# A change to a kernel

A Trainium2 kernel in Tile for eight cores. Each change is traced through the code before it is run; then its result is given, and at the end why.

## The inputs

From the reference program:

~~~python
kernel_name = 'mk_adaln_ffn_d1_seqx_r4_ec64cc'
~~~

The reference program's inputs, by name, type and shape, before any split over the cores:

~~~text
x: bfloat16 [64, 64, 1024]
cond_128: bfloat16 [64, 128]
fside_S_0: bfloat16 [64]
L0_cond_weight: bfloat16 [64, 16, 9]
L0_cond_c_weight: bfloat16 [64, 128]
L0_ffn_gate_w: bfloat16 [1025, 3]
L0_ffn_gate_b: bfloat16 [3]
L0_ffn_w1: bfloat16 [3, 1024, 1024]
L0_ffn_b1: bfloat16 [3, 1024]
L0_ffn_w2: bfloat16 [3, 1024, 1024]
L0_ffn_b2: bfloat16 [3, 1024]
~~~

## The kernel

This version passes the check below. Lines that stand in the diff are not repeated here, as marked.

~~~python
import ml_dtypes
import numpy as np
# ... lines 3 to 9 stand in the diff
F32 = mybir.dt.float32
ALU = mybir.AluOpType
ACT = mybir.ActivationFunctionType
AX = mybir.AxisListType
def input_shard_spec():
# ... lines 15 to 34 stand in the diff
    ph = lambda q: logical_to_physical_core_id(q, arm.node_id_4, trn_type="TRN2")
    return lg % 8, ph(lg), lambda r: ph(lg - lg % 8 + r)
def kernel(tc, ins, outs):
    nc = tc.nc
    x, cond, cbias = ins["x"], ins["cond_128"], ins["fside_S_0"]
    cw, ccw = ins["L0_cond_weight"], ins["L0_cond_c_weight"]
    gw, gb = ins["L0_ffn_gate_w"], ins["L0_ffn_gate_b"]
    w1, b1, w2, b2 = ins["L0_ffn_w1"], ins["L0_ffn_b1"], ins["L0_ffn_w2"], ins["L0_ffn_b2"]
    out = outs[0]
    const_d = nc.inline_tensor(consts(), name="const_c")
    V = nc.vector
    OK = "the indices are computed in range"
    def load_regs(ap, eng, hi):
        return nc.values_load_multi_w_load_instructions(ap, engines=[eng], min_val=0, max_val=hi, skip_runtime_bounds_check_because=OK)[1]
    man = tc.manual_schedule()
    man.__enter__()
    with tc.sbuf_pool(name="cst", bufs=1) as cst, tc.sbuf_pool(name="wk", bufs=2) as wk:
        w1p_cm = tc.sbuf_pool(name="w1p", bufs=1)
# ... lines 53 to 59 stand in the diff
        warm = cst.tile([128, 512], BF, name="warm")
        V.memset(warm[:], 0.0)
        ones = cst.tile([128, 1], F32, name="ones")
        V.memset(ones[:], 1.0)
        V.memset(xp[:, :, 0:4], 0.0)
        V.memset(xp[:, :, 1028:1040], 0.0)
        hush = cst.tile([128, 2], F32, name="hush")
        nc.scalar.activation(hush[:, 0:1], ones[:], ACT.Exp)
        for p in range(4):
            nc.sync.dma_start(out=xp[:, p, 4:1028], in_=x[2 * p:2 * p + 2].rearrange("n c l -> (n c) l"))
        ccn = cst.tile([64, 128], BF, name="ccn")
# ... lines 71 to 97 stand in the diff
            ps0 = pa.tile([128, 4, 512], F32, name="ps0", tag="ps")
            def heat(n):
# ... lines 100 to 109 stand in the diff
            for k in range(9):
                for r in range(4):
                    ps = su[32 * r:32 * r + 32, 0, 64 * k:64 * k + 64] if k < 8 else su[32 * r:32 * r + 32, 1, 0:64]
                    nc.tensor.matmul(ps, wm[:, 8 - k].rearrange("o c i -> o (c i)"), ident[0:64, 0:64], start=True, stop=True, skip_group_check=True, tile_position=(0, 32 * r))
            heat(4)
# ... lines 115 to 124 stand in the diff
                    s0, s1 = max(0, u - 8), min(7, u)
                    for r in range(4):
                        nc.tensor.matmul(
# ... lines 128 to 263 stand in the diff
            for e in range(3):
# ... lines 265 to 304 stand in the diff
            V.tensor_tensor(out=lg[:], in0=lg[:], in1=bc3(mx[:]), op=ALU.subtract)
            nc.scalar.activation(E[:], lg[:], ACT.Exp)
            nc.scalar.activation(hush[:, 1:2], ones[:], ACT.Tanh)
        def gates_2():
            sc = cst.tile([128, 4, 8], F32, name="sc")
            c = lambda i: sc[:, :, i:i + 1]
            e = lambda i: E[:, :, i:i + 1]
            V.tensor_tensor(out=c(1), in0=e(0), in1=e(1), op=ALU.max)
            V.tensor_tensor(out=c(0), in0=e(0), in1=e(1), op=ALU.min)
            V.tensor_reduce(out=c(3), in_=E[:], op=ALU.add, axis=AX.X)
            V.tensor_tensor(out=c(2), in0=c(1), in1=e(2), op=ALU.min)
            V.tensor_tensor(out=c(4), in0=c(1), in1=e(2), op=ALU.max)
            V.reciprocal(c(3), c(3))
            V.tensor_tensor(out=c(5), in0=c(0), in1=c(2), op=ALU.max)
            V.tensor_tensor(out=sc[:, :, 4:6], in0=sc[:, :, 4:6], in1=c(3).to_broadcast([128, 4, 2]), op=ALU.mult)
# ... lines 320 to 369 stand in the diff
                c = C[:, p, k, e:e + 1]
# ... lines 371 to 377 stand in the diff
                    b = o()
                    V.tensor_tensor(out=b[:], in0=t[:], in1=a[:], op=ALU.add)
                else:
                    nc.scalar.activation(t[:], zb[:], ACT.Tanh if e == 0 else ACT.Gelu)
                    b = o()
                    if n:
                        V.scalar_tensor_tensor(out=b[:], in0=t[:], scalar=c, in1=a[:], op0=ALU.mult, op1=ALU.add)
                    else:
                        V.tensor_scalar(out=b[:], in0=t[:], scalar1=c, scalar2=None, op0=ALU.mult)
                a = b
            at[u] = a
        def l1_tr(u):
            hf, p, k = u
            tp = pz.tile([128, 4, 128], BF, name="tp")
            for j in range(4):
                nc.tensor.transpose(tp[:, j, :], at[u][:, 128 * j:128 * j + 128], ident[:])
            nc.scalar.copy(actT[p, k][:, 4 * hf:4 * hf + 4, :], tp[:])
        xbs = {}
        def xbias(p, exs=(0, 1, 2)):
            if 0 in exs:
# ... lines 398 to 412 stand in the diff
                l1_act(units[0])
            else:
                l1_bias(u)
# ... lines 416 to 486 stand in the diff
~~~

## The check

Each version is built for the chip and then run in the instruction-level simulator with its race detector on. The run must end, and the outputs must be finite and agree with the reference within bounds. A version can fail by a data race, a semaphore race, a deadlock, NaN or inf, wrong values, a read of memory that it has not written, or a refusal by the build. The simulator fills memory that was never written with NaN and refuses most reads of bytes that still belong to an earlier tile. Tile gives a tile its slot at its first write; tiles of one tag take their slots in the order in which the code first writes them, while other ready work may be reordered; a deadlock over slots is found when the kernel is built. The race detector takes semaphore waits and drains, with what follows from them, as order. Queue order serves between TensorE's matmuls and transposes, except in the row-tile case below; on another engine it does not order a compute instruction's write after an earlier compute instruction's read, whatever the distance. It also counts as data races, when nothing orders them, two engines on one PSUM bank and 32-partition quadrant, reads included; two matmuls from different row tiles of one tiling mode into one bank and quadrant; and two Pool instructions in which different Q7 cores both read or both write the same 16 partitions, the cores being counted from each operand's start partition. A wait on an engine's compute instruction covers its earlier compute instructions. Most reads of SBUF or PSUM bytes last written under another tensor's name are refused, padding included.

## Change 1, to the kernel above

~~~diff
--- before.py
+++ after.py
@@ -3,7 +3,6 @@
 from concourse import mybir, bass
 from concourse.libnrt import TRN2_NUM_CORES_PER_NODE as NODE, PhysicalAddress, get_dma_mask_from_physical, logical_to_physical_core_id
 from concourse.kernels.custom_comms.operand import DstId, remote_transfer
-from concourse.kernels.custom_comms.mesh import tile_mesh_allgather_device
 I32 = mybir.dt.int32
 ET = mybir.EngineType
 BF = mybir.dt.bfloat16
@@ -15,20 +14,16 @@
     ax = ("core_a", "core_b", "hbm")
     return {"x": (ax, None, None), "cond_128": (ax, None)}
 def consts():
-    c = np.zeros((128, 192), np.float32)
+    c = np.zeros((128, 160), np.float32)
     c[:, 0:128] = np.eye(128)
-    k = c[:, 128:]
-    k[:, 0:8] = np.arange(8)
-    k[:8, 8:16] = np.triu(np.ones((8, 8)), 1)
-    k[:, 16:24] = 1
-    k[:, 24:33] = [0, 0, 0, 2, 2, 2, 1, 1, 1]
-    k[:8, 33] = np.arange(8)
-    k[:, 34] = np.arange(128) % 64
-    k[:, 35:38] = np.arange(3)
-    k[:, 38:46] = [2, 2, 4, 4, 6, 6, 8, 8]
-    k[:, 46:50] = [1, 3, 5, 7]
-    k[:, 56] = np.arange(128) // 16 % 2 == 0
-    k[:, 57] = np.arange(128) // 16 % 2 == 1
+    k, q = c[:, 128:], np.arange(128)
+    k[:, 0] = q // 16 % 2 == 0
+    k[:, 1] = q // 16 % 2 == 1
+    k[:, 2] = (q % 32 >= 4) & (q % 32 < 8)
+    k[:, 3] = (q % 32 < 4) * 1.0 - k[:, 2]
+    k[:, 4:8] = (q % 32 < 8)[:, None] & (q[:, None] % 4 == np.arange(4))
+    k[:8, 8:16] = np.eye(8)
+    k[:, 16:22] = [2, 2, 2, 1, 1, 1]
     return c.astype(ml_dtypes.bfloat16)
 def cores(arm):
     lg = arm.logical % NODE
@@ -53,7 +48,7 @@
         w1p = w1p_cm.__enter__()
         wn = cst.tile([64, 16, 9], BF, name="wn")
         nc.sync.dma_start(out=wn[:], in_=cw[:, :, :])
-        cb = cst.tile([128, 192], BF, name="cb")
+        cb = cst.tile([128, 160], BF, name="cb")
         nc.sync.dma_start(out=cb[:], in_=const_d[:])
         ident = cb[:, 0:128]
         xp = cst.tile([128, 4, 1040], BF, name="xp", tag="xp")
@@ -71,27 +66,23 @@
         nc.gpsimd.dma_start(out=ccn[:], in_=ccw[:, :])
         cn = cst.tile([8, 128], BF, name="cn")
         nc.gpsimd.dma_start(out=cn[:], in_=cond[:, :])
-        biasb = cst.tile([128, 64], BF, name="biasb")
-        nc.gpsimd.dma_start(out=biasb[:], in_=cbias[:].unsqueeze(0).to_broadcast([128, 64]))
+        biasb = cst.tile([1, 64], BF, name="biasb")
+        nc.gpsimd.dma_start(out=biasb[:], in_=cbias[:].unsqueeze(0))
         gwm = cst.tile([128, 8, 3], BF, name="gwm")
         nc.gpsimd.dma_start(out=gwm[:], in_=gw[0:1024, :].rearrange("(m s) e -> m s e", s=8))
         gwl = cst.tile([128, 3], BF, name="gwl")
         nc.gpsimd.dma_start(out=gwl[:], in_=gw[1024:1025, :].to_broadcast([128, 3]))
         gbb = cst.tile([128, 3], BF, name="gbb")
         nc.gpsimd.dma_start(out=gbb[:], in_=gb[:].unsqueeze(0).to_broadcast([128, 3]))
-        W1 = []
-        for hf in range(2):
-            W1.append(w1p.tile([128, 3, 8, 512], BF, name=f"w1_{hf}"))
-            for e in range(3):
-                nc.sync.dma_start(out=W1[hf][:, e], in_=w1[e, :, 512 * hf:512 * hf + 512].rearrange("(m s) f -> m s f", s=8))
-            if hf == 0:
-                b1b = cst.tile([128, 3, 1024], BF, name="b1b")
-                nc.sync.dma_start(out=b1b[:], in_=b1[:, :].unsqueeze(0).to_broadcast([128, 3, 1024]))
-        hT = cst.tile([128, 8, 8, 64], BF, name="hT", tag="hT")
+        W1 = [w1p.tile([128, 3, 8, 512], BF, name=f"w1_{hf}") for hf in range(2)]
+        def load_w1(hf, e):
+            nc.sync.dma_start(out=W1[hf][:, e], in_=w1[e, :, 512 * hf:512 * hf + 512].rearrange("(m s) f -> m s f", s=8))
+        for e in range(3):
+            load_w1(0, e)
+        load_w1(1, 0)
+        hT = w1p.tile([128, 8, 8, 64], BF, name="hT")
         h0lo = cst.tile([128, 8, 8], BF, name="h0lo")
-        h0f = cst.tile([128, 8, 8], F32, name="h0f")
         A = cst.tile([128, 8, 2], F32, name="A")
-        ctxb = cst.tile([128, 8, 64], F32, name="ctxb")
         wr = cst.tile([128, 9, 64], BF, name="wr")
         with tc.psum_pool(name="pa", bufs=2) as pa:
             su = pa.tile([128, 4, 512], F32, name="su", tag="ps")
@@ -100,10 +91,10 @@
                 for _ in range(n):
                     nc.tensor.matmul(ps0[:, 3, :], warm[:, 0:128], warm[:], start=True, stop=True)
             wm = cst.tile([64, 9, 2, 16], BF, name="wm")
-            ck = cst.tile([128, 64], F32, name="ck")
-            V.tensor_copy(ck[:], cb[:, 128:192])
+            ck = cst.tile([128, 32], F32, name="ck")
+            V.tensor_copy(ck[:], cb[:, 128:160])
             for c in range(2):
-                V.tensor_scalar(out=wm[:, :, c, :], in0=wn[:].rearrange("o i k -> o k i"), scalar1=ck[0:64, 56 + c:57 + c], scalar2=None, op0=ALU.mult)
+                V.tensor_scalar(out=wm[:, :, c, :], in0=wn[:].rearrange("o i k -> o k i"), scalar1=ck[0:64, c:c + 1], scalar2=None, op0=ALU.mult)
             heat(8)
             nc.tensor.matmul(su[:, 2, 0:64], ccn[:], ident[0:64, 0:64], start=True, stop=True)
             nc.tensor.matmul(su[:, 2, 64:72], cn[:], ident[0:8, 0:8], start=True, stop=True)
@@ -115,10 +106,28 @@
             V.tensor_copy(wr[:, 0:5, :], su[:, 0, 0:320].rearrange("p (k c) -> p k c", c=64))
             nc.scalar.copy(wr[:, 5:8, :], su[:, 0, 320:512].rearrange("p (k c) -> p k c", c=64))
             nc.scalar.copy(wr[:, 8, :], su[:, 1, 0:64])
-            cwT = cst.tile([128, 72], BF, name="cwT")
-            V.tensor_copy(cwT[:], su[:, 2, 0:72])
-            cTb = cst.tile([128, 8, 128], BF, name="cTb", tag="at00")
-            V.tensor_copy(cTb[:], cwT[:, 64:72].unsqueeze(2).to_broadcast([128, 8, 128]))
+            ones32 = cst.tile([1, 32], BF, name="ones32")
+            V.memset(ones32[:], 1.0)
+            cTr = cst.tile([128, 2, 32], BF, name="cTr")
+            V.memset(cTr[:], 0.0)
+            cwT = cst.tile([128, 64], BF, name="cwT")
+            V.tensor_copy(cwT[:], su[:, 2, 0:64])
+            for g in range(2):
+                V.tensor_copy(cTr[:, :, 4 * g:4 * g + 4], su[:, 2, 64:72].rearrange("m (p i) -> m i p", i=2))
+            sel = cst.tile([128, 4, 128], BF, name="sel")
+            V.tensor_copy(sel[:], cb[:, 132:136].unsqueeze(2).to_broadcast([128, 4, 128]))
+            for r in range(4):
+                cx = su[32 * r:32 * r + 32, 3, 0:32]
+                co = slice(32 * (r % 2), 32 * (r % 2) + 32)
+                nc.tensor.matmul(cx, cTr[:, r // 2, :], cwT[:, co], start=True, stop=False, skip_group_check=True, tile_position=(0, 32 * r))
+                nc.tensor.matmul(cx, ones32[:], biasb[:, co], start=False, stop=True, skip_group_check=True, tile_position=(0, 32 * r))
+            chi = cst.tile([128, 32], BF, name="chi")
+            clo = cst.tile([128, 32], F32, name="clo")
+            ctx = cst.tile([128, 8, 32], BF, name="ctx")
+            V.tensor_copy(chi[:], su[:, 3, 0:32])
+            V.tensor_scalar(out=clo[:], in0=su[:, 3, 0:32], scalar1=ck[:, 2:3], scalar2=None, op0=ALU.mult)
+            V.scalar_tensor_tensor(out=ctx[:], in0=chi[:].unsqueeze(1).to_broadcast([128, 8, 32]), scalar=ck[:, 3:4],
+                                   in1=clo[:].unsqueeze(1).to_broadcast([128, 8, 32]), op0=ALU.mult, op1=ALU.add)
             for p in range(4):
                 ps = pa.tile([128, 4, 512], F32, name="ps") if p else ps0
                 for u in range(16):
@@ -128,136 +137,87 @@
                             ps[:, r, s0 * 32:(s1 + 1) * 32],
                             xp[32 * r:32 * r + 32, p, u:u + 1017:8],
                             wr[32 * r:32 * r + 32, 8 - u + s0:8 - u + s1 + 1, 32 * (r % 2):32 * (r % 2) + 32],
-                            start=(u == 0), stop=(u == 15), skip_group_check=True)
-                if p == 0:
-                    for n in range(8):
-                        nc.tensor.matmul(su[:, 3, 64 * n:64 * n + 64], cTb[:, n, :], cwT[:, 0:64], start=True, stop=True)
-                    V.tensor_tensor(out=ctxb[:], in0=su[:, 3, :].rearrange("p (n c) -> p n c", n=8), in1=biasb[:].unsqueeze(1).to_broadcast([128, 8, 64]), op=ALU.add)
-                nc.scalar.copy(h0f[:, 2 * p:2 * p + 2, :], ps[:, 0:4:2, 0:256:32])
+                            start=(u == 0), stop=False, skip_group_check=True)
+                for r in range(4):
+                    nc.tensor.matmul(ps[:, r, 0:256], sel[32 * r:32 * r + 32, p, :], ctx[32 * r:32 * r + 32].rearrange("j s c -> j (s c)"), start=False, stop=True, skip_group_check=True)
                 for n2 in range(2):
                     n = 2 * p + n2
-                    pv = ps[:, 2 * n2:2 * n2 + 2, 0:256].rearrange("p h (s c) -> p h s c", c=32)
-                    V.tensor_tensor(out=hT[:, :, n, :].rearrange("p s (h c) -> p h s c", h=2), in0=pv,
-                                    in1=ctxb[:, n, :].rearrange("p (h c) -> p h c", h=2).unsqueeze(2).to_broadcast([128, 2, 8, 32]), op=ALU.add)
+                    V.tensor_copy(hT[:, :, n, :].rearrange("p s (h c) -> p h s c", h=2), ps[:, 2 * n2:2 * n2 + 2, 0:256].rearrange("p h (s c) -> p h s c", c=32))
                     if n < 7:
                         junk = wk.tile([128, 8, 64], BF, name="junk", tag="t", bufs=3)
                         nc.scalar.activation(junk[:, :, 0:19], hT[:, :, n, 0:19], ACT.Abs, accum_out=A[:, n, 0:1])
                         nc.scalar.activation(junk[:, :, 19:64], hT[:, :, n, 19:64], ACT.Abs, accum_out=A[:, n, 1:2])
-            V.tensor_tensor(out=h0f[:], in0=h0f[:], in1=ctxb[:, :, 0:1].to_broadcast([128, 8, 8]), op=ALU.add)
-            V.tensor_tensor(out=h0lo[:], in0=h0f[:], in1=hT[:, :, :, 0].rearrange("p s n -> p n s"), op=ALU.subtract)
+                V.tensor_tensor(out=h0lo[:, 2 * p:2 * p + 2, :], in0=ps[:, 0:4:2, 0:256:32], in1=hT[:, :, 2 * p:2 * p + 2, 0].rearrange("p s n -> p n s"), op=ALU.subtract)
             V.tensor_reduce(out=A[:, 7, 0:1], in_=hT[:, :, 7, 0:19], op=ALU.add, axis=AX.XY, apply_absolute_value=True)
             V.tensor_reduce(out=A[:, 7, 1:2], in_=hT[:, :, 7, 19:64], op=ALU.add, axis=AX.XY, apply_absolute_value=True)
-        hs = cst.tile([128, 8, 8, 64], BF, name="hs")
-        info = cst.tile([8, 16], F32, name="info")
-        infb = cst.tile([8, 18], BF, name="infb")
-        ir = cst.tile([1, 3, 8], I32, name="ir")
-        ohx = cst.tile([8, 8, 64], BF, name="ohx")
-        with tc.psum_pool(name="pb", bufs=1) as pb:
-            g0 = pb.tile([8, 3], F32, name="g0")
+        pz_cm = tc.psum_pool(name="pz", bufs=2)
+        pz = pz_cm.__enter__()
+        gt = pz.tile([128, 512], F32, name="gt", bufs=1)
+        g0, gs, rows = gt[0:8, 0:3], gt[0:8, 8:10], gt[0:1, 16:32].rearrange("a (b k) -> a b k", k=2)
+        glog, ginf = gt[:, 32:44].rearrange("t (p e) -> t p e", p=4), gt[:, 64:104].rearrange("t (p e) -> t p e", p=4)
+        for s in range(8):
+            nc.tensor.matmul(g0, hT[:, s, :, 0], gwm[:, s, :], start=(s == 0), stop=False, skip_group_check=True)
+        for s in range(8):
+            nc.tensor.matmul(g0, h0lo[:, :, s], gwm[:, s, :], start=False, stop=(s == 7), skip_group_check=True)
+        for j in range(2):
+            nc.tensor.matmul(gs[:, j:j + 1], A[:, :, j], ones[:], start=True, stop=True, skip_group_check=True)
+        for p in range(4):
             for s in range(8):
-                nc.tensor.matmul(g0[:], hT[:, s, :, 0], gwm[:, s, :], start=(s == 0), stop=False)
-            for s in range(8):
-                nc.tensor.matmul(g0[:], h0lo[:, :, s], gwm[:, s, :], start=False, stop=(s == 7))
-            gs = pb.tile([8, 2], F32, name="gs")
-            for j in range(2):
-                nc.tensor.matmul(gs[:, j:j + 1], A[:, :, j], ones[:], start=True, stop=True)
-            hot = pb.tile([128, 512], F32, name="hot")
-            def heat2(n):
-                for _ in range(n):
-                    nc.tensor.matmul(hot[:], warm[:, 0:128], warm[:], start=True, stop=True)
-            heat2(5)
-            iota, tri, one8 = ck[0:8, 0:8], ck[0:8, 8:16], ck[0:8, 16:24]
-            L = cst.tile([8, 3], F32, name="L")
-            d = cst.tile([8, 8], F32, name="d")
-            B = cst.tile([8, 3], F32, name="B")
-            M = cst.tile([8, 3], F32, name="M")
-            H = cst.tile([8, 2, 4], F32, name="H")
-            od = cst.tile([8, 2, 3, 8], F32, name="od")
-            Lo = cst.tile([8, 3], F32, name="Lo")
-            V.memset(B[:], 0.0)
-            V.memset(M[:, 0:1], 6.0)
-            V.memset(M[:, 2:3], 7.0)
-            V.memset(H[:], 0.0)
-            V.memset(od[:], 0.0)
-            V.memset(Lo[:], 0.0)
-            V.tensor_copy(infb[:, 17:18], ck[0:8, 33:34])
-            V.tensor_tensor(out=L[:], in0=g0[:], in1=gbb[0:8, :], op=ALU.add)
-            V.tensor_scalar(out=d[:, 0:1], in0=gs[:, 0:1], scalar1=1.0 / (19 * 1024), scalar2=1e-8, op0=ALU.mult, op1=ALU.add)
-            V.tensor_scalar(out=d[:, 1:2], in0=gs[:, 1:2], scalar1=1.0 / (45 * 1024), scalar2=None, op0=ALU.mult)
-            V.tensor_scalar(out=L[:], in0=L[:], scalar1=d[:, 0:1], scalar2=None, op0=ALU.mult)
-            V.reciprocal(d[:, 2:3], d[:, 0:1])
-            V.scalar_tensor_tensor(out=L[:], in0=gwl[0:8, :], scalar=d[:, 1:2], in1=L[:], op0=ALU.mult, op1=ALU.add)
-            V.tensor_tensor(out=info[:, 0:1], in0=d[:, 1:2], in1=d[:, 2:3], op=ALU.mult)
-            Q = cst.tile([8, 3, 2], F32, name="Q")
-            L0 = L[:, 0:1].to_broadcast([8, 2])
-            V.tensor_tensor(out=Q[:, 0, :], in0=L0, in1=L[:, 1:3], op=ALU.is_ge)
-            V.tensor_tensor(out=Q[:, 1:3, 0], in0=L0, in1=L[:, 1:3], op=ALU.is_lt)
-            V.tensor_tensor(out=Q[:, 1, 1:2], in0=L[:, 1:2], in1=L[:, 2:3], op=ALU.is_ge)
-            V.tensor_tensor(out=Q[:, 2, 1:2], in0=L[:, 1:2], in1=L[:, 2:3], op=ALU.is_lt)
-            W = cst.tile([8, 3], F32, name="W")
-            V.tensor_tensor(out=W[:], in0=Q[:, :, 0], in1=Q[:, :, 1], op=ALU.add)
-            V.tensor_tensor(out=info[:, 1:10].rearrange("b (k e) -> b k e", k=3), in0=W[:].unsqueeze(1).to_broadcast([8, 3, 3]),
-                            in1=ck[0:8, 24:33].rearrange("b (k e) -> b k e", k=3), op=ALU.is_equal)
-            X = info[:, 1:4]
-            RC = pb.tile([8, 2, 3], F32, name="RC")
-            nc.tensor.matmul(RC[:, 1, :], one8, X, start=True, stop=True)
-            nc.tensor.matmul(RC[:, 0, :], tri, X, start=True, stop=True)
-            heat2(6)
-            V.tensor_copy(Lo[:, 1:2], X[:, 0:1])
-            V.tensor_scalar(out=Lo[:, 0:1], in0=X[:, 0:1], scalar1=-1.0, scalar2=1.0, op0=ALU.mult, op1=ALU.add)
-            lf = cst.tile([8, 3], F32, name="lf")
-            lx = cst.tile([8, 3], F32, name="lx")
-            t0 = cst.tile([8, 3], F32, name="t0")
-            t1 = cst.tile([8, 3], F32, name="t1")
-            V.tensor_tensor(out=od[:, 0], in0=RC[:, 1, :].unsqueeze(2).to_broadcast([8, 3, 8]), in1=ck[0:8, 38:46].unsqueeze(1).to_broadcast([8, 3, 8]), op=ALU.is_ge)
-            V.tensor_tensor(out=od[:, 1, :, 0:4], in0=RC[:, 1, :].unsqueeze(2).to_broadcast([8, 3, 4]), in1=ck[0:8, 46:50].unsqueeze(1).to_broadcast([8, 3, 4]), op=ALU.is_equal)
-            V.tensor_reduce(out=H[:, :, 1:4], in_=od[:], op=ALU.add, axis=AX.X)
-            V.tensor_tensor(out=lf[:], in0=RC[:, 0, :], in1=H[:, 0, 1:4], op=ALU.is_equal)
-            V.tensor_tensor(out=B[:, 1:3], in0=H[:, 0, 0:2], in1=H[:, 0, 1:3], op=ALU.add)
-            V.tensor_scalar(out=M[:, 1:2], in0=H[:, 1, 1:2], scalar1=6.0, scalar2=None, op0=ALU.add)
-            V.tensor_tensor(out=lx[:], in0=X, in1=lf[:], op=ALU.mult)
-            V.tensor_tensor(out=t0[:], in0=RC[:, 0, :], in1=B[:], op=ALU.add)
-            V.tensor_tensor(out=lf[:], in0=lf[:], in1=M[:], op=ALU.mult)
-            V.scalar_tensor_tensor(out=t1[:], in0=H[:, 1, 1:4], scalar=1.0, in1=Lo[:], op0=ALU.subtract, op1=ALU.add)
-            V.tensor_reduce(out=d[:, 3:4], in_=lx[:], op=ALU.add, axis=AX.X)
-            V.tensor_tensor(out=t0[:], in0=t0[:], in1=lf[:], op=ALU.max)
-            V.tensor_scalar(out=t1[:], in0=t1[:], scalar1=-1.0, scalar2=None, op0=ALU.mult)
-            V.tensor_tensor(out=t0[:], in0=t0[:], in1=X, op=ALU.mult)
-            S = info[:, 10:16].rearrange("b (k e) -> b k e", k=2)
-            V.scalar_tensor_tensor(out=S[:, 0, :], in0=t1[:], scalar=d[:, 3:4], in1=Lo[:], op0=ALU.mult, op1=ALU.add)
-            V.tensor_reduce(out=d[:, 4:5], in_=t0[:], op=ALU.add, axis=AX.X)
-            V.tensor_tensor(out=t1[:], in0=X, in1=S[:, 0, :], op=ALU.add)
-            oh = cst.tile([8, 2, 8], F32, name="oh")
-            V.tensor_scalar(out=oh[:, 0, :], in0=iota, scalar1=d[:, 4:5], scalar2=None, op0=ALU.is_equal)
-            V.tensor_scalar(out=oh[:, 1, :], in0=iota, scalar1=d[:, 4:5], scalar2=2.0, op0=ALU.is_equal, op1=ALU.mult)
-            V.tensor_scalar(out=S[:, 1, :], in0=t1[:], scalar1=-1.0, scalar2=1.0, op0=ALU.mult, op1=ALU.add)
-            rows = pb.tile([1, 3, 8], F32, name="rows")
-            nc.tensor.matmul(rows[:, 0, :], ck[0:8, 33:34], oh[:, 0, :], start=True, stop=True)
+                nc.tensor.matmul(glog[:, p, :], hT[:, s, 2 * p:2 * p + 2, :].rearrange("m n c -> m (n c)"), gwm[:, s, :], start=(s == 0), stop=(s == 7), skip_group_check=True)
+        hot = pz.tile([128, 512], F32, name="z", bufs=3)
+        def heat2(n):
+            for _ in range(n):
+                nc.tensor.matmul(hot[:], warm[:, 0:128], warm[:], start=True, stop=True)
+        L = cst.tile([8, 3], F32, name="L")
+        d = cst.tile([8, 4], F32, name="d")
+        m = cst.tile([8, 2], F32, name="m")
+        S = cst.tile([8, 2], F32, name="S")
+        ir = cst.tile([1, 8, 2], I32, name="ir")
+        V.tensor_tensor(out=L[:], in0=g0, in1=gbb[0:8, :], op=ALU.add)
+        V.tensor_scalar(out=d[:, 0:1], in0=gs[:, 0:1], scalar1=1.0 / (19 * 1024), scalar2=1e-8, op0=ALU.mult, op1=ALU.add)
+        V.tensor_scalar(out=d[:, 1:2], in0=gs[:, 1:2], scalar1=1.0 / (45 * 1024), scalar2=None, op0=ALU.mult)
+        V.tensor_scalar(out=L[:], in0=L[:], scalar1=d[:, 0:1], scalar2=None, op0=ALU.mult)
+        V.scalar_tensor_tensor(out=L[:], in0=gwl[0:8, :], scalar=d[:, 1:2], in1=L[:], op0=ALU.mult, op1=ALU.add)
+        V.tensor_tensor(out=m[:, 0:1], in0=L[:, 0:1], in1=L[:, 1:2], op=ALU.min)
+        V.tensor_tensor(out=m[:, 1:2], in0=L[:, 1:2], in1=L[:, 2:3], op=ALU.min)
+        V.tensor_tensor(out=S[:, 0:1], in0=L[:, 0:1], in1=m[:, 1:2], op=ALU.is_lt)
+        V.tensor_tensor(out=S[:, 1:2], in0=m[:, 0:1], in1=L[:, 2:3], op=ALU.is_lt)
+        heat2(8)
+        for k in range(2):
+            nc.tensor.matmul(rows[:, :, k], S[:, k:k + 1], ck[0:8, 8:16], start=True, stop=True, skip_group_check=True)
+        heat2(4)
+        V.tensor_copy(ir[:], rows)
+        regs = lambda eng: [r for b in (0, 2) for r in load_regs(ir[0:1, b:(2 if b == 0 else 8), :].rearrange("a b k -> a (b k)"), eng, 1)]
+        re, rs = regs(ET.PE), regs(ET.SP)
+        inf = cst.tile([8, 10], F32, name="inf")
+        infb = cst.tile([8, 10], BF, name="infb")
+        Q = cst.tile([8, 3, 2], F32, name="Q")
+        W = cst.tile([8, 3], F32, name="W")
+        oc = cst.tile([8, 8, 64], BF, name="oc")
+        V.tensor_copy(oc[:], cb[0:8, 136:144].unsqueeze(2).to_broadcast([8, 8, 64]))
+        L0 = L[:, 0:1].to_broadcast([8, 2])
+        V.tensor_tensor(out=Q[:, 0, :], in0=L0, in1=L[:, 1:3], op=ALU.is_ge)
+        V.tensor_tensor(out=Q[:, 1:3, 0], in0=L0, in1=L[:, 1:3], op=ALU.is_lt)
+        V.tensor_tensor(out=Q[:, 1, 1:2], in0=L[:, 1:2], in1=L[:, 2:3], op=ALU.is_ge)
+        V.tensor_tensor(out=Q[:, 2, 1:2], in0=L[:, 1:2], in1=L[:, 2:3], op=ALU.is_lt)
+        V.reciprocal(d[:, 2:3], d[:, 0:1])
+        V.tensor_tensor(out=W[:], in0=Q[:, :, 0], in1=Q[:, :, 1], op=ALU.add)
+        V.tensor_tensor(out=inf[:, 0:1], in0=d[:, 1:2], in1=d[:, 2:3], op=ALU.mult)
+        V.tensor_tensor(out=inf[:, 2:8].rearrange("b (k e) -> b k e", k=2), in0=W[:].unsqueeze(1).to_broadcast([8, 2, 3]),
+                        in1=ck[0:8, 16:22].rearrange("b (k e) -> b k e", k=2), op=ALU.is_equal)
+        V.tensor_scalar(out=inf[:, 8:10], in0=W[:, 0:3:2], scalar1=0.0, scalar2=None, op0=ALU.is_equal)
+        V.tensor_copy(infb[:, 0:1], inf[:, 0:1])
+        V.tensor_copy(infb[:, 2:10], inf[:, 2:10])
+        V.tensor_tensor(out=infb[:, 1:2], in0=inf[:, 0:1], in1=infb[:, 0:1], op=ALU.subtract)
+        one = lambda ap: ap.rearrange("m a f -> m (a f)")
+        b1m = cst.tile([128, 4, 2, 1024], BF, name="b1m")
+        b2b = cst.tile([128, 3, 1024], BF, name="b2b")
+        for p in range(4):
             for k in range(2):
-                for e in range(1, 3):
-                    nc.tensor.matmul(rows[:, 1 + k, :], S[:, k, e:e + 1], oh[:, e - 1, :], start=(e == 1), stop=(e == 2))
-            heat2(3)
-            V.tensor_copy(ir[:], rows[:])
-            rn = load_regs(ir[0:1, 0, :], ET.DVE, 7)
-            for q in range(8):
-                V.tensor_copy(hs[:, :, q, :], hT[:, :, bass.ds(rn[q], 1), :].rearrange("m s n c -> m s (n c)"))
-            re = load_regs(ir[0:1, 1:3, :].rearrange("a k b -> a (k b)"), ET.PE, 2)
-            rd = load_regs(ir[0:1, 1:3, :].rearrange("a k b -> a (k b)"), ET.DVE, 2)
-            rs = load_regs(ir[0:1, 0, :], ET.SP, 7)
-            sa, sb = load_regs(ir[0:1, 2, 6:8], ET.SP, 2)
-            V.tensor_copy(infb[:, 0:16], info[:])
-            V.tensor_tensor(out=infb[:, 16:17], in0=info[:, 0:1], in1=infb[:, 0:1], op=ALU.subtract)
-            V.tensor_copy(ohx[:], oh[:, 0, :].unsqueeze(2).to_broadcast([8, 8, 64]))
-        lhs = lambda p, s: hs[:, s, 2 * p:2 * p + 2, :].rearrange("m n c -> m (n c)")
-        one = lambda ap: ap.rearrange("m a f -> m (a f)")
-        b1m = cst.tile([128, 1024], BF, name="b1m")
-        for h, r in ((0, sa), (1, sb)):
-            nc.sync.dma_start(out=b1m[64 * h:64 * h + 64, :], in_=b1[bass.ds(r, 1), :].to_broadcast([64, 1024]))
-        w1x = []
-        def load_w1x(hf):
-            w1x.append(w1p.tile([128, 8, 512], BF, name=f"w1x{hf}", tag="w1x"))
-            nc.sync.dma_start(out=w1x[hf][:], in_=w1[bass.ds(sb, 1), :, 512 * hf:512 * hf + 512].rearrange("a (m s) f -> m (a s) f", s=8))
-        load_w1x(0)
+                for i in range(2):
+                    nc.sync.dma_start(out=b1m[64 * i:64 * i + 64, p, k, :], in_=b1[k:k + 2, :][bass.ds(rs[2 * (2 * p + i) + k], 1), :].to_broadcast([64, 1024]))
+            if p < 2:
+                load_w1(1, 1 + p)
         W2 = []
         def load_w2(dh):
             W2.append(cst.tile([128, 3, 8, 512], BF, name=f"w2_{dh}"))
@@ -265,40 +225,23 @@
                 nc.sync.dma_start(out=W2[dh][:, e], in_=w2[e, :, 512 * dh:512 * dh + 512].rearrange("(j p) d -> p j d", p=128))
         load_w2(0)
         load_w2(1)
-        xr, w2x = [], []
-        b2b = cst.tile([128, 3, 1024], BF, name="b2b")
-        def load_rest():
-            nc.sync.dma_start(out=b2b[:], in_=b2[:, :].unsqueeze(0).to_broadcast([128, 3, 1024]))
-            for p in range(4):
-                xr.append(wk.tile([128, 1024], BF, name="xr", bufs=4))
-                for h in range(2):
-                    nc.sync.dma_start(out=xr[p][64 * h:64 * h + 64, :], in_=x[bass.ds(rs[2 * p + h], 1)].rearrange("n c l -> (n c) l"))
-            for dh, (tag, w) in enumerate((("hT", 512), ("xp", 520))):
-                w2x.append(cst.tile([128, 8, w], BF, name=f"w2x{dh}", tag=tag))
-                nc.sync.dma_start(out=w2x[dh][:, :, 0:512], in_=w2[bass.ds(sb, 1), :, 512 * dh:512 * dh + 512].rearrange("a (j p) d -> p (a j) d", p=128))
+        nc.sync.dma_start(out=b2b[:], in_=b2[:, :].unsqueeze(0).to_broadcast([128, 3, 1024]))
         K = cst.tile([128, 4, 3], F32, name="K")
         C = cst.tile([128, 4, 2, 3], F32, name="C")
-        C2 = cst.tile([128, 4, 2], F32, name="C2")
-        ti = cst.tile([128, 4, 18], F32, name="ti")
-        rowf = cst.tile([128, 4], F32, name="rowf")
-        def gates_mm(pz):
-            gt = pz.tile([128, 4, 32], F32, name="gt", bufs=1)
+        C2 = cst.tile([128, 4], F32, name="C2")
+        ti = cst.tile([128, 4, 10], F32, name="ti")
+        def gates_mm():
             for p in range(4):
-                oc = ohx[:, 2 * p:2 * p + 2, :].rearrange("b i c -> b (i c)")
-                nc.tensor.matmul(gt[:, p, 0:18], oc, infb[:], start=True, stop=True)
-                for s in range(8):
-                    nc.tensor.matmul(gt[:, p, 20:23], lhs(p, s), gwm[:, s, :], start=(s == 0), stop=(s == 7))
-            return gt
+                nc.tensor.matmul(ginf[:, p, :], oc[:, 2 * p:2 * p + 2, :].rearrange("b i c -> b (i c)"), infb[:], start=True, stop=True, skip_group_check=True)
         lg = cst.tile([128, 4, 3], F32, name="lg")
         t3 = cst.tile([128, 4, 3], F32, name="t3")
         mx = cst.tile([128, 4, 1], F32, name="mx")
         E = cst.tile([128, 4, 3], F32, name="E")
         bc3 = lambda a: a.to_broadcast([128, 4, 3])
-        def gates_1(gt):
-            V.tensor_copy(ti[:], gt[:, :, 0:18])
-            V.tensor_tensor(out=lg[:], in0=gt[:, :, 20:23], in1=gbb[:].unsqueeze(1).to_broadcast([128, 4, 3]), op=ALU.add)
-            V.scalar_tensor_tensor(out=rowf[:], in0=gt[:, :, 17], scalar=64.0, in1=ck[:, 34:35].to_broadcast([128, 4]), op0=ALU.mult, op1=ALU.add)
-            V.tensor_tensor(out=ti[:, :, 0:1], in0=ti[:, :, 0:1], in1=ti[:, :, 16:17], op=ALU.add)
+        def gates_1():
+            V.tensor_copy(ti[:], ginf)
+            V.tensor_tensor(out=lg[:], in0=glog, in1=gbb[:].unsqueeze(1).to_broadcast([128, 4, 3]), op=ALU.add)
+            V.tensor_tensor(out=ti[:, :, 0:1], in0=ti[:, :, 0:1], in1=ti[:, :, 1:2], op=ALU.add)
             V.tensor_tensor(out=t3[:], in0=gwl[:].unsqueeze(1).to_broadcast([128, 4, 3]), in1=bc3(ti[:, :, 0:1]), op=ALU.mult)
             V.tensor_tensor(out=lg[:], in0=lg[:], in1=t3[:], op=ALU.add)
             V.tensor_reduce(out=mx[:], in_=lg[:], op=ALU.max, axis=AX.X)
@@ -320,50 +263,34 @@
             V.scalar_tensor_tensor(out=c(6), in0=c(4), scalar=1e-8, in1=c(5), op0=ALU.add, op1=ALU.add)
             V.reciprocal(c(6), c(6))
             V.tensor_tensor(out=sc[:, :, 4:6], in0=sc[:, :, 4:6], in1=c(6).to_broadcast([128, 4, 2]), op=ALU.mult)
-            V.tensor_tensor(out=K[:], in0=ti[:, :, 4:7], in1=bc3(c(4)), op=ALU.mult)
-            V.tensor_tensor(out=t3[:], in0=ti[:, :, 7:10], in1=bc3(c(5)), op=ALU.mult)
+            V.tensor_tensor(out=K[:], in0=ti[:, :, 2:5], in1=bc3(c(4)), op=ALU.mult)
+            V.tensor_tensor(out=t3[:], in0=ti[:, :, 5:8], in1=bc3(c(5)), op=ALU.mult)
             V.tensor_tensor(out=K[:], in0=K[:], in1=t3[:], op=ALU.add)
-            V.tensor_tensor(out=C[:], in0=ti[:, :, 10:16].rearrange("t p (k e) -> t p k e", k=2), in1=K[:].unsqueeze(2).to_broadcast([128, 4, 2, 3]), op=ALU.mult)
-            V.tensor_scalar(out=C2[:], in0=C[:, :, :, 2], scalar1=0.5, scalar2=None, op0=ALU.mult)
-        every = cst.tile([128, 8, 4], F32, name="every")
-        rowi = cst.tile([128, 8, 4], I32, name="rowi")
-        rowj = cst.tile([128, 2, 2, 8], I32, name="rowj")
-        rowl = cst.tile([128, 3, 4], I32, name="rowl")
-        def share_rows():
-            tile_mesh_allgather_device(tc, every[:], rowf[:], "R p f -> S p R f", replica_groups=[list(range(8))])
-        def row_index():
-            for r in range(8):
-                V.tensor_scalar(out=rowi[:, r, :], in0=every[:, r, :], scalar1=512.0 * r, scalar2=None, op0=ALU.add)
-            V.tensor_copy(rowl[:], rowi[:, 5:8, :])
-            for dh in range(2):
-                V.tensor_scalar(out=rowj[:, dh], in0=rowi[:, :, 2:4].rearrange("t r p -> t p r"), scalar1=2.0, scalar2=float(dh), op0=ALU.mult, op1=ALU.add)
+            V.tensor_copy(C[:, :, 0, 0], K[:, :, 0])
+            V.tensor_copy(C[:, :, 1, 2], K[:, :, 2])
+            V.tensor_tensor(out=C[:, :, :, 1], in0=ti[:, :, 8:10], in1=K[:, :, 1:2].to_broadcast([128, 4, 2]), op=ALU.mult)
+            V.tensor_scalar(out=C2[:], in0=K[:, :, 2], scalar1=0.5, scalar2=None, op0=ALU.mult)
         actT = {(p, k): cst.tile([128, 8, 128], BF, name=f"at{p}{k}", tag=f"at{p}{k}") for p in range(4) for k in range(2)}
         units = [(hf, p, k) for hf in range(2) for p in range(4) for k in range(2)]
         zt, at = {}, {}
-        pz_cm = tc.psum_pool(name="pz", bufs=2)
-        pz = pz_cm.__enter__()
         def l1_mm(u):
             hf, p, k = u
             z = zt[u] = pz.tile([128, 512], F32, name="z", bufs=3)
-            for s in range(8):
-                st = dict(start=(s == 0), stop=(s == 7))
-                if (p, k) == (3, 1):
-                    st["skip_group_check"] = True
-                    nc.tensor.matmul(z[0:64, :], hs[:, s, 6, :], one(W1[hf][:, bass.ds(re[8 + 6], 1), s, :]), **st)
-                    nc.tensor.matmul(z[64:128, :], hs[:, s, 7, :], w1x[hf][:, s, :], **st)
-                else:
-                    nc.tensor.matmul(z[:], lhs(p, s), one(W1[hf][:, bass.ds(re[8 * k + 2 * p], 1), s, :]), **st)
+            for arm in tc.Switch({ET.PE: re[2 * (2 * p + 1) + k]}, 2):
+                for s in range(8):
+                    st = dict(start=(s == 0), stop=(s == 7), skip_group_check=True)
+                    nc.tensor.matmul(z[0:64, :], hT[:, s, 2 * p, :], one(W1[hf][:, k:k + 2][:, bass.ds(re[2 * (2 * p) + k], 1), s, :]), **st)
+                    nc.tensor.matmul(z[64:128, :], hT[:, s, 2 * p + 1, :], W1[hf][:, k + arm, s, :], **st)
         zbs = {}
         def l1_bias(u):
             hf, p, k = u
             f = slice(512 * hf, 512 * hf + 512)
             zb = zbs[u] = wk.tile([128, 512], F32, name="zb", bufs=4)
-            bias = b1m[:, f] if (p, k) == (3, 1) else one(b1b[:, bass.ds(rd[8 * k + 2 * p], 1), f])
-            V.tensor_tensor(out=zb[:], in0=zt[u][:], in1=bias, op=ALU.add)
+            V.tensor_tensor(out=zb[:], in0=zt[u][:], in1=b1m[:, p, k, f], op=ALU.add)
         def l1_act(u):
             hf, p, k = u
             zb = zbs[u]
-            use = {0: (0, 1), 1: (1, 2)}[k] if p < 3 else (0, 1, 2)
+            use = ((0, 1), (1, 2))[k]
             a = None
             for n, e in enumerate(use):
                 t = wk.tile([128, 512], BF, name="t", tag="t", bufs=3)
@@ -371,7 +298,7 @@
                 last = n == len(use) - 1
                 o = lambda: wk.tile([128, 512], BF, name="af", bufs=LAG + 2) if last else wk.tile([128, 512], BF, name="a", bufs=2)
                 if e == 2:
-                    c2 = C2[:, p, k:k + 1]
+                    c2 = C2[:, p:p + 1]
                     nc.scalar.activation(t[:], zb[:], ACT.Tanh, scale=0.5)
                     V.tensor_scalar(out=t[:], in0=t[:], scalar1=c2, scalar2=c2, op0=ALU.mult, op1=ALU.add)
                     V.tensor_tensor(out=t[:], in0=t[:], in1=zb[:], op=ALU.mult)
@@ -398,15 +325,14 @@
                 xbs[p] = wk.tile([128, 1024], F32, name="xb")
             xb = xbs[p]
             for ex in exs:
-                V.scalar_tensor_tensor(out=xb[:], in0=b2b[:, ex], scalar=K[:, p, ex:ex + 1], in1=xr[p][:] if ex == 0 else xb[:], op0=ALU.mult, op1=ALU.add)
+                V.scalar_tensor_tensor(out=xb[:], in0=b2b[:, ex], scalar=K[:, p, ex:ex + 1], in1=xp[:, p, 4:1028] if ex == 0 else xb[:], op0=ALU.mult, op1=ALU.add)
         LAG = 4
         for i, u in enumerate(units):
             l1_mm(u)
             if i == 0:
-                gt = gates_mm(pz)
+                gates_mm()
                 l1_bias(u)
-                gates_1(gt)
-                share_rows()
+                gates_1()
             elif i == 1:
                 l1_bias(u)
                 gates_2()
@@ -416,71 +342,52 @@
                 l1_act(units[i - 1])
                 if i >= 13:
                     xbias(0, (i - 13,))
-            if i == 7:
-                load_w1x(1)
-                load_rest()
             if i >= LAG:
                 l1_tr(units[i - LAG])
         l1_act(units[-1])
-        row_index()
         w1p_cm.__exit__(None, None, None)
         man.__exit__(None, None, None)
         man = tc.manual_schedule(engines={ET.PE, ET.DVE, ET.Activation, ET.Pool})
         man.__enter__()
-        chunks = [(0, 0, 1024), (1, 0, 1024), (2, 0, 512), (2, 512, 512), (3, 0, 512), (3, 512, 512)]
+        whole = out[:, :, :].rearrange("n c l -> (n c) l").rearrange("(q p t) l -> t q p l", q=8, p=4)
+        pieces = [(p, lo, 512) for p in range(3) for lo in (0, 512)] + [(3, 0, 512), (3, 512, 256), (3, 768, 256)]
         with tc.sbuf_pool(name="rvp", bufs=1) as rvp:
-            rv = [[rvp.tile([128, n], BF, name=f"rv{i}_{r}") for r in range(1, 8)] for i, (p, lo, n) in enumerate(chunks)]
-            with tc.collective(replica_groups=[list(range(8))], shared_outs=[t[:] for l in rv for t in l], sems=len(chunks)) as cc:
+            rv = [rvp.tile([128, 7, n], BF, name=f"rv{p}_{lo}") for p, lo, n in pieces]
+            with tc.collective(replica_groups=[list(range(8))], shared_outs=[t[:] for t in rv], sems=len(pieces)) as cc:
                 def send(i, src):
-                    p, lo, n = chunks[i]
+                    p, lo, n = pieces[i]
                     for arm in tc.SwitchCoreId([ET.Pool, ET.SP], n=4 * NODE):
                         r, ps, of = cores(arm)
                         if r:
                             pa = PhysicalAddress.from_phys(of(0))
                             cc.remote_dma_fused([remote_transfer(dst_ids=[DstId(rid=pa.rid, pnc=pa.pnc)], dma_engine_mask=get_dma_mask_from_physical(ps, of(0)),
-                                                                 remote_sem=cc.sems[i].sem, src=src, dst=rv[i][r - 1][:])])
-                        else:
-                            if i == 0:
-                                cc.wait_entry_barrier(synchronizes=[src])
-                            total = sum(bin(get_dma_mask_from_physical(of(q), ps)).count("1") for q in range(1, 8))
-                            cc.wait_inc(cc.sems[i], total, acquire=[t[:] for t in rv[i]])
-                            dst = out[:, :, :].rearrange("n c l -> (n c) l") if n == 1024 else out[:, :, :].rearrange("n c (h l) -> (n c h) l", h=2)
-                            for q in range(8):
-                                if q < 5:
-                                    ix = rowi[:, q, p:p + 1] if n == 1024 else rowj[:, lo // 512, p - 2, q:q + 1]
-                                    w = nc.gpsimd.indirect_dma_start(dst[:], bass.IndirectOffsetOnAxis(ap=ix, axis=0), rv[i][q - 1][:] if q else src, None)
-                                    mark(w)
-                            for q in range(5, 8):
-                                for h in range(2):
-                                    mark(nc.sync.dma_start(out=out[:, :, lo:lo + n].rearrange("n c l -> (n c) l")[bass.ds(rr[h][(q - 5) * 4 + p], 64), :], in_=rv[i][q - 1][64 * h:64 * h + 64, :]))
+                                                                 remote_sem=cc.sems[i].sem, src=src, dst=rv[i][:, r - 1, :])])
+                            continue
+                        if i == 0:
+                            cc.wait_entry_barrier(synchronizes=[src])
+                        mark(nc.sync.dma_start(out=whole[:, 0, p, lo:lo + n], in_=src))
+                        cc.wait_inc(cc.sems[i], sum(bin(get_dma_mask_from_physical(of(q), ps)).count("1") for q in range(1, 8)), acquire=[rv[i][:]])
+                        mark(nc.sync.dma_start(out=whole[:, 1:8, p, lo:lo + n], in_=rv[i][:]))
                 def mark(w):
                     tc.add_to_no_dep_group("rows", w.ins)
                     tc.declare_no_dep(w.ins, group="rows", reason="each rank, position and half writes rows of its own")
-                rr = [load_regs(rowl[64 * h:64 * h + 1, :, :].rearrange("a q p -> a (q p)"), ET.SP, 4096 - 64) for h in range(2)]
                 late = list(units[-LAG:])
-                for p in range(4):
-                    xb = xbs[p]
-                    ob = wk.tile([128, 1024], BF, name="ob")
-                    for dh in range(2):
-                        sl = slice(512 * dh, 512 * dh + 512)
-                        o = pz.tile([128, 512], F32, name="o")
-                        for j in range(8):
-                            nc.tensor.matmul(o[:], actT[p, 0][:, j, :], one(W2[dh][:, bass.ds(re[2 * p], 1), j, :]), start=(j == 0), stop=False, skip_group_check=True)
-                        for j in range(8):
-                            st = dict(start=False, stop=(j == 7), skip_group_check=True)
-                            if p < 3:
-                                nc.tensor.matmul(o[:], actT[p, 1][:, j, :], one(W2[dh][:, bass.ds(re[8 + 2 * p], 1), j, :]), **st)
-                            else:
-                                nc.tensor.matmul(o[0:64, :], actT[p, 1][:, j, 0:64], one(W2[dh][:, bass.ds(re[8 + 6], 1), j, :]), **st)
-                                nc.tensor.matmul(o[64:128, :], actT[p, 1][:, j, 64:128], w2x[dh][:, j, 0:512], **st)
-                        if late:
-                            l1_tr(late.pop(0))
-                        V.tensor_tensor(out=ob[:, sl], in0=o[:], in1=xb[:, sl], op=ALU.add)
-                        if p >= 2:
-                            send(2 * p - 2 + dh, ob[:, sl])
-                    if p < 2:
-                        send(p, ob[:])
-                    if p < 3:
+                for i, (p, lo, n) in enumerate(pieces):
+                    if lo == 0:
+                        ob = wk.tile([128, 1024], BF, name="ob")
+                    o = pz.tile([128, 512], F32, name="o")[:, 0:n]
+                    dh, w = lo // 512, slice(lo % 512, lo % 512 + n)
+                    for k in range(2):
+                        for arm in tc.Switch({ET.PE: re[2 * (2 * p + 1) + k]}, 2):
+                            for j in range(8):
+                                st = dict(start=(k == j == 0), stop=(k == 1 and j == 7), skip_group_check=True)
+                                nc.tensor.matmul(o[0:64, :], actT[p, k][:, j, 0:64], one(W2[dh][:, k:k + 2][:, bass.ds(re[2 * (2 * p) + k], 1), j, w]), **st)
+                                nc.tensor.matmul(o[64:128, :], actT[p, k][:, j, 64:128], W2[dh][:, k + arm, j, w], **st)
+                    if late:
+                        l1_tr(late.pop(0))
+                    V.tensor_tensor(out=ob[:, lo:lo + n], in0=o, in1=xbs[p][:, lo:lo + n], op=ALU.add)
+                    send(i, ob[:, lo:lo + n])
+                    if lo + n == 1024 and p < 3:
                         xbias(p + 1)
         pz_cm.__exit__(None, None, None)
     man.__exit__(None, None, None)
~~~

### Trace

1. The diff, in order.
 - Import of the mesh allgather goes. `consts` shrinks to 160 columns: masks in `ck` 0..3, selector 4..7, identity 8..15, `[2,2,2,1,1,1]` at 16..21.
 - `biasb` becomes [1,64]. `b1b`, `h0f`, `ctxb`, `cTb` go. `hT` moves into pool `w1p`. `load_w1` splits the W1 loads.
 - Context is computed by matmuls into `su` bank 3, split into hi/lo, and added to `ps` by a `sel` matmul.
 - The `pb` pool and the sorting of samples go. `pz` opens earlier, with one bank `gt` for five small results. `ir` is [1,8,2].
 - `b1m` becomes [128,4,2,1024]. `w1x`, `w2x`, `xr` go. Gates use a 10-column `inf`.
 - `l1_mm` and the second layer use `tc.Switch` on PE plus a dynamic slice. `xbias` reads `xp`.
 - Output: nine pieces, nine semaphores, `rv` tiles [128,7,n], two sync DMAs per piece instead of indirect DMAs.

2. Context matmul. `cTr` is zeroed, then columns 0..3 and 4..7 receive `su[:, 2, 64:72]` as [m,i,p]. For r=0, rows 0..3 of `cx` hold samples 0,2,4,6, channels 0..31; for r=3, i=1 gives samples 1,3,5,7, channels 32..63. The conv puts sample n2=r//2, half r%2, in bank r, so the layouts agree. `ones32` [1,32] against `biasb[:, co]` [1,32] adds the bias to all 32 rows, with `start=False` after a `start=True` on the same quadrant. Could two row tiles collide there? Both start at row 0 and r changes only the column tile, so each quadrant has ordered TensorE writes. All 128 partitions of columns 0..31 are written before `chi` and `clo` read them.

3. Hi/lo. Rows j=0..3: `ck` column 3 is 1, column 2 is 0, so `ctx` is the rounded value. Rows 4..7: -1 times hi plus the full value, the residue. Rows 8..31 are 0 times a finite number. `sel` picks j with j%4==p and j<8, that is p and p+4. `sel` K=32 at 32r, output bank r: the same row tile as the conv into that bank. The conv's last matmul now has `stop=False` and `sel` closes with `stop=True`. Only u=0 has `start=True`; it clears the bank, and s=7 first writes its columns at u=7. The sum is right.

4. `h0lo[:, 2 * p:2 * p + 2, :]` takes `ps[:, 0:4:2, 0:256:32]`, shape [128,2,8], minus `hT[..., 0]` as p n s. One PSUM input, legal for VectorE. Tile orders the next use of the slot behind these reads.

5. PSUM space: `gt` 1, `z` 3, `tp` 2, `o` 2, together 8 banks. `hot` carries `name="z"` with 3 bufs. Is the name the tag? Other unnamed-variable tiles, such as `name="xr"` in an append and `ps` in a loop, share by name; so `hot` takes a `z` slot. `hot` is last written by `heat2(4)`, before `l1_mm`, and its slot is reused by the third unit.

6. The shared bank `gt`. Order on PE: g0 (16 matmuls), gs, four `glog` groups, rows, ginf. Does any `start=True` fall inside an open group? g0 ends with `stop` before gs; each p of `glog` runs s=0..7 without a break; rows and ginf are single matmuls. The Trainium skill's PSUM page says `first_mm` clears bits and not data, so finished columns remain readable. VectorE reads of g0 beside PE writes in the bank: Tile serializes a same-bank pair within one tensor. Ranges 0:3, 8:10, 16:32, 32:44, 64:104 are disjoint.

7. Selection. Let expert 0 be lowest: S0=1, min(L0,L1)=L0 below L2 gives S1=1, experts 1 and 2. Expert 1 lowest: S0=0, S1=1, experts 0 and 2. Expert 2 lowest: S0=0, S1=0, experts 0 and 1. Slot k uses expert k+S[k], inside `k:k+2`. `rows[:, :, k]` multiplies S's column by the identity, out [1,8] step 2, so `ir[b,k]=S[b,k]`. The register list has 4 plus 12 values, index 2b+k: `re[2 * (2 * p) + k]` is sample 2p, and `re[2 * (2 * p + 1) + k]` sample 2p+1.

8. Coefficients. W counts wins 2, 1, 0. `inf[:, 2:8]` marks top and second; columns 8, 9 mark expert 0 or 2 dropped. `C[..., k, 1]` is K1 in slot 0 if expert 0 dropped, in slot 1 if expert 2 dropped. K0 is zero when expert 0 is dropped, so the unconditional `C[:, :, 0, 0]` is harmless; the same holds for K2. Is a never-written column read? `C[:,:,0,2]` and `C[:,:,1,0]` are not: `use` is (0,1) for k=0 and (1,2) for k=1. `inf` column 1 is unwritten but the copies take 0:1 and 2:10, and `infb` column 1 is written by the subtraction. Closed.

9. First layer. `z[0:64]` and `z[64:128]` are separate quadrants, each with its own start at s=0. `W1[hf][:, k + arm, s, :]` is [128,512]; the dynamic one becomes [128,512] through `one`. W1[1] experts 1 and 2 are queued in the `b1m` loop at p=0 and p=1, before units 8..15 read them. `b1m[64 * i:..., p, k, :]` covers all p, k, i. Both arms write one tile and only one runs; `z` is read by `l1_bias` outside the Switch. How `tc.Switch` is built does not show in the printed lines; nothing in its use contradicts `SwitchCoreId`.

10. Waits of SP. Its queue needs `ir` for `rs`, which VectorE writes after `rows`; that needs `hT`, `h0lo`, `gwm`, `gbb`, `gwl`, `A`, `ones` and `ck`, all loaded or computed earlier. The W1[1] loads behind it are needed only later. No cycle. Removed `w2x` and `xr` waits go with their tiles; `xp` is no longer overwritten, so `xp[:, p, 4:1028]` holds x rows in (n c) order under its own name.

11. Second layer. Pieces 0..3 pop units (1,2,0), (1,2,1), (1,3,0), (1,3,1); p=2 starts at piece 4 and finds them. Piece 8: lo=768, n=256, dh=1, w=256:512. `k == j == 0` starts both halves once. xbias runs at pieces 1, 3, 5, ahead of the next p.

12. Output. `w1p` held 49152+8192 = 57344 bytes; `rv` is 7·4096·2 = 57344. In `cst` and `wk`, `b1m` adds 14336, and a few KiB come with `sel`, `ctx` and others; gone are b1b 6144, ctxb 2048, hT 8192, hs 8192, xr 8192. Total falls. `whole` maps row q·512+p·128+t, and the local order is now unsorted, so the rows fit. Sender r writes `[:, r - 1, :]`; the wait sums seven senders and acquires all of `rv[i]` before the sync DMA reads it. Does the sync DMA of `src` race with the next `ob`? The DMA's read is a Tile access of `ob`, so the reuse of its slot at p+2 waits. The `rows` group drops only output orders, and pieces and q are disjoint there.

13. Could peers write `rv` over a live `hT`? `hT` is released through `w1p` just as W1 is, and its last reads are the PE matmuls of unit 15, like W1's. The peers' ready signal is the collective's and its call is unaltered.

14. Forecast: no fault is found. The riskiest new access is the PE-only Switch writing a PSUM tile first inside its arms; the reader outside, `in0=zt[u][:]`, is one tile for both arms, which closes the data side. Residual doubt lies in how the builder takes that Switch. A pass is expected.

Verdict before the run: it passes the check (chance of passing: 75 in 100).

### Result

The version passed the check.

## Why change 1 passed

A near version read memory that it had not written, or went out of bounds:

~~~text
concourse.bass_interp.WorkerFailure: Worker process crashed during simulation: 1 (exit code 1), 2 (exit code 1), 3 (exit code 1), 4 (exit code 1), 5 (exit code 1), 6 (exit code 1), 7 (exit code 1), 8 (exit code 1)
Worker 1 raised RuntimeError: Attempt to read data for sbuf tensor inf_694 (id: 45) accessed memory that's partially uninitialized
(The other workers' errors are in this exception's `raised`, and on stderr.)
~~~

From that version to this one:

~~~diff
--- before.py
+++ after.py
@@ -207,5 +207,6 @@
                         in1=ck[0:8, 16:22].rearrange("b (k e) -> b k e", k=2), op=ALU.is_equal)
         V.tensor_scalar(out=inf[:, 8:10], in0=W[:, 0:3:2], scalar1=0.0, scalar2=None, op0=ALU.is_equal)
-        V.tensor_copy(infb[:], inf[:])
+        V.tensor_copy(infb[:, 0:1], inf[:, 0:1])
+        V.tensor_copy(infb[:, 2:10], inf[:, 2:10])
         V.tensor_tensor(out=infb[:, 1:2], in0=inf[:, 0:1], in1=infb[:, 0:1], op=ALU.subtract)
         one = lambda ap: ap.rearrange("m a f -> m (a f)")
~~~

The near version broke at the new tile `inf`, [8, 10]. Its columns are written in pieces: column 0 by the `d[:, 1:2]` times `d[:, 2:3]` product, columns 2 to 7 by the `is_equal` against `ck[0:8, 16:22]`, columns 8 and 9 by `inf[:, 8:10]`. Column 1 is never written, because it is only the place kept in `infb` for the low part of the ratio.

This version copies `infb[:, 0:1]` and `infb[:, 2:10]` separately, and the subtraction then writes `infb[:, 1:2]`. All ten columns of `infb` are therefore written before the `ginf` matmuls read `infb[:]`.

The near version had the single copy `V.tensor_copy(infb[:], inf[:])`, which reads column 1. Its message names `inf_694` as "partially uninitialized", and the two versions differ only in that copy. The rule, that a `V.tensor_copy` that reads unwritten bytes of a tile is refused, comes from the stated check and the message. That the later subtraction would have overwritten the bad column did not help, since the read itself is refused.

Another partly written tile, `C`, holds by its use: `use = ((0, 1), (1, 2))[k]` never touches `C[:, :, 0, 2]` or `C[:, :, 1, 0]`.

On a chip. No chip run of this version is shown, and a pass in the simulator leaves that open.

The trace in hindsight. The forecast was right. Step 8 decided it: it found `inf` column 1 unwritten and closed it with the two copies.

Step 12 holds in "Total falls". The named losses b1b 6144, ctxb 2048, hT 8192, hs 8192 and xr 8192 sum to 32768 bytes in `cst` and `wk`, against 14336 for `b1m` and a few KiB for the small new tiles. `hT` moved into `w1p`, where it takes the 8192 bytes that the `w1x` tile held before, so `w1p` keeps its size. Its `w1p` figure, 2·24576 + 8192 = 57344, and its `rv` figure, 57344, recount correctly.

Step 13 is false where it says that the collective's call is unaltered: the diff gives `tc.collective` a new `shared_outs=[t[:] for t in rv]` and `sems=len(pieces)`, and only `cc.wait_entry_barrier(synchronizes=[src])` keeps its arguments. Step 13 also rested on the collective's unseen ready signal, and steps 9 and 14 on how `tc.Switch` is built. The pass settles both for the simulator, and the space as well.

To carry over. When a tile is filled column by column and one column is kept for a later value, check that every whole-tile copy or matmul operand reads only columns already written, even where the copied column is overwritten next.
